# A change to a kernel

A Trainium2 kernel in Tile. Each change is traced through the code before it is run; then its result is given, and at the end why.

## The inputs

From the reference program:

~~~python
kernel_name = 'mk_adj_preln_d4_adj_512_44c83b'
~~~

The reference program's inputs, by name, type and shape:

~~~text
x: float32 [3327, 512]
adj: int32 [3327, 3327]
L0_gnn_W: float32 [512, 512]
L0_gnn_a_src: float32 [8, 64]
L0_gnn_a_dst: float32 [8, 64]
L1_gnn_W: float32 [512, 512]
L1_gnn_a_l: float32 [4, 128]
L1_gnn_a_r: float32 [4, 128]
L2_gnn_W: float32 [512, 512]
L2_gnn_attn: float32 [1024, 1]
L3_gnn_W: float32 [8, 512, 64]
L3_gnn_a: float32 [8, 128]
~~~

## The kernel

This version passes the check below. Parts that the changes do not touch are left out, as marked.

~~~python
import itertools
from contextlib import ExitStack
import concourse.bass as bass
import concourse.tile as tile
from concourse import mybir
from concourse.ap import dram_disjoint_views
from concourse.masks import make_identity
from concourse._compat import with_exitstack
F32 = mybir.dt.float32
U8 = mybir.dt.uint8
BF16 = mybir.dt.bfloat16
I32 = mybir.dt.int32
AF = mybir.ActivationFunctionType
OP = mybir.AluOpType
AX = mybir.AxisListType
P = 128
SLOPE = 0.2
EPS = 1e-5
TINY = 1e-37
HEADS = [8, 4, 1, 8]
SELF = [True, True, False, False]
ELU = [False, True, True, False]
BANK = 512
KMAX = 40
SEGS = 16
CAPS = [36, 25, 23, 22, 21, 21, 20, 20, 19, 19, 18, 18, 17, 17, 17, 16, 16, 15, 15, 15, 14, 14, 13, 13, 12, 11]
BOOST = 4096.0
FAR = -30000.0
ROW = 528
# ... lines 30 to 36 stand in the diff
    nc = tc.nc
    N, F = adjT.shape[0], x.shape[1]
    NT = (N + P - 1) // P
    KC = F // P
    NL = len(HEADS)
    HF = F // 2
    def rows(t):
        return min(P, N - t * P)
    def width(blks):
        return len(blks) * P
    def split(n):
        cuts = [(NT * i + n - 1) // n for i in range(n + 1)]
        return [list(range(a, b)) for a, b in zip(cuts, cuts[1:])]
    EARLY = 1
    CHUNKS = [split(2), split(2), split(6), split(2)]
    WMAX = max(len(b) for c in CHUNKS for b in c) * P
    const = ctx.enter_context(tc.tile_pool(name="const", bufs=1))
    wpool = ctx.enter_context(tc.tile_pool(name="wpool", bufs=1))
    vpool = ctx.enter_context(tc.tile_pool(name="vpool", bufs=NT + EARLY))
    cpool = ctx.enter_context(tc.tile_pool(name="cpool", bufs=2))
    xpool = ctx.enter_context(tc.tile_pool(name="xpool", bufs=15))
    apool = ctx.enter_context(tc.tile_pool(name="apool", bufs=3))
    mpool = ctx.enter_context(tc.tile_pool(name="mpool", bufs=4))
    epool = ctx.enter_context(tc.tile_pool(name="epool", bufs=3))
    work = ctx.enter_context(tc.tile_pool(name="work", bufs=2))
    small = ctx.enter_context(tc.tile_pool(name="small", bufs=4))
    dram = ctx.enter_context(tc.tile_pool(name="dram", bufs=1, space=bass.MemoryType.DRAM))
    ps_o = ctx.enter_context(tc.tile_pool(name="ps_o", bufs=5, space=bass.MemoryType.PSUM))
    ps_t = ctx.enter_context(tc.tile_pool(name="ps_t", bufs=1, space=bass.MemoryType.PSUM))
    ps_v = ctx.enter_context(tc.tile_pool(name="ps_v", bufs=1, space=bass.MemoryType.PSUM))
    ident = const.tile([P, P], F32, name="ident")
    make_identity(nc, ident)
    minus_half = const.tile([P, 1], F32, name="minus_half")
    nc.gpsimd.memset(minus_half, -0.5)
    ones = const.tile([P, 1], F32, name="ones")
    nc.gpsimd.memset(ones, 1.0)
    loops_d = [dram.tile([rows(t), NT * P], U8, name=f"loops_{t}") for t in range(NT)]
    plain_d = [dram.tile([rows(t), NT * P], U8, name=f"plain_{t}") for t in range(NT)]
    x_d = [[x[t * P:t * P + rows(t), :] for t in range(NT)]]
    for l in range(1, NL):
        x_d.append([dram.tile([rows(t), F], F32, name=f"x_{l}_{t}") for t in range(NT)])
    x_d.append([out[t * P:t * P + rows(t), :] for t in range(NT)])
    def first_mask(t, blks):
        p, c0, wd = rows(t), blks[0] * P, width(blks)
        a = epool.tile([P, WMAX], I32, name="a", tag="e")
        real = min(N - c0, wd)
        nc.sync.dma_start(a[:p, :real], adjT[t * P:t * P + p, c0:c0 + real])
        m = mpool.tile([P, WMAX], U8, name="m")
        nc.vector.tensor_scalar(m[:p, :real], a[:p, :real], 0.0, None, OP.is_gt)
        if real < wd:
            nc.gpsimd.memset(m[:p, real:wd], 1)
        if t in blks:
            d0 = t * P - c0
            dg = work.tile([P, P], U8, name="dg")
            nc.vector.tensor_copy(dg[:p, :p], m[:p, d0:d0 + p])
            loop = work.tile([P, P], F32, name="loop")
            nc.vector.tensor_tensor(loop[:p, :p], a[:p, d0:d0 + p], ident[:p, :p], OP.add)
            nc.vector.tensor_scalar(m[:p, d0:d0 + p], loop[:p, :p], 0.0, None, OP.is_gt)
            nc.sync.dma_start(plain_d[t][:, t * P:t * P + p], dg[:p, :p])
            if d0:
                nc.sync.dma_start(plain_d[t][:, c0:t * P], m[:p, :d0])
            if d0 + p < wd:
                nc.sync.dma_start(plain_d[t][:, t * P + p:c0 + wd], m[:p, d0 + p:wd])
        else:
            nc.sync.dma_start(plain_d[t][:, c0:c0 + wd], m[:p, :wd])
        nc.sync.dma_start(loops_d[t][:, c0:c0 + wd], m[:p, :wd])
        return m
    def load_mask(l, t, blks):
        p, c0, wd = rows(t), blks[0] * P, width(blks)
        m = mpool.tile([P, WMAX], U8, name="m")
        nc.sync.dma_start(m[:p, :wd], (loops_d if SELF[l] else plain_d)[t][:, c0:c0 + wd])
        return m
    class Layer:
        def __init__(self, l):
            self.l, self.H, self.D = l, HEADS[l], F // HEADS[l]
            H, D = self.H, self.D
            self.DV = D + 1 if H > 1 else D
            self.w = wpool.tile([P, KC, 2, HF + 8], F32, name="w")
            for s in range(2):
                nc.scalar.dma_start(self.w[:, :, s, :HF],
                                    ws[l][:, s * HF:(s + 1) * HF].rearrange("(k p) n -> p k n", p=P))
            for s in range(2):
# ... lines 119 to 121 left out
                for k in range(KC):
# ... lines 123 to 126 left out
                    nc.vector.tensor_reduce(self.w[:, k, s, HF:HF + H],
                                            prod.rearrange("p (h d) -> p h d", d=D), AX.X, OP.add)
# ... lines 129 to 134 left out
        def project(self, t, xt):
# ... lines 136 to 151 left out
            if not SELF[l]:
                nc.vector.tensor_reduce(self.hs[:, t, :], hT[:, :, :p], AX.X, OP.add)
            pv = ps_v.tile([P, 2, BANK], F32, name="pv")
# ... lines 155 to 175 left out
        def targets(self, tiles):
            H = self.H
            n = len(tiles) * H
            flat = work.tile([P, P], F32, name="flat")
            nc.gpsimd.tensor_copy(flat[:, :n].rearrange("p (t h) -> p t h", h=H),
                                  self.ab[:, tiles[0]:tiles[-1] + 1, 0, :H])
# ... lines 182 to 185 left out
            nc.sync.dma_start(self.aT[tiles[0] * H:tiles[0] * H + n, :], aTs[:n])
# ... lines 187 to 192 left out
        def mean(self):
            hm = small.tile([P, KC], F32, name="hm")
            nc.vector.tensor_reduce(hm, self.hs.rearrange("p t k -> p k t"), AX.X, OP.add)
            nc.vector.tensor_scalar(hm, hm, 1.0 / N, None, OP.mult)
            pv = ps_v.tile([P, 2, BANK], F32, name="pv")
# ... lines 198 to 204 left out
    def elu(y, r, wd):
# ... lines 206 to 210 left out
        nc.vector.scalar_tensor_tensor(th[:r, :wd], neg[:r, :wd], 1.0, th[:r, :wd], OP.add, OP.mult)
        nc.vector.scalar_tensor_tensor(y[:r, :wd], y[:r, :wd], 0.0, th[:r, :wd], OP.max, OP.add)
    def attend(L, blks, heads, per_bank, xs, us, mean, first):
        l, H, D, DV = L.l, L.H, L.D, L.DV
        wd = width(blks)
        arows = [L.target_row(h, blks) for h in heads]
        every = [(h, b) for h in heads for b in blks]
        slots = [every[i:i + per_bank] for i in range(0, len(every), per_bank)]
        po = [ps_o.tile([P, BANK], F32, name="po") for _ in slots]
# ... lines 220 to 224 left out
        for t in range(NT):
            p = rows(t)
            m = first_mask(t, blks) if first else load_mask(l, t, blks)
            for h, arow in zip(heads, arows):
                e = epool.tile([P, WMAX], F32, name="e")
                nc.scalar.activation(e[:p, :wd], arow[:p, :wd], AF.Relu, bias=-1.0,
                                     scale=L.ab[:p, t, 1, h:h + 1])
                nc.vector.scalar_tensor_tensor(e[:p, :wd], e[:p, :wd], 1.0, m[:p, :wd], OP.add, OP.mult)
                if acc is not None:
                    nc.vector.scalar_tensor_tensor(acc[:p, :wd], e[:p, :wd], L.c[:p, t, h:h + 1],
                                                   acc[:p, :wd], OP.mult, OP.add)
                for b in blks:
                    o, o0 = where[h, b]
                    e0 = (b - blks[0]) * P
                    dst, mov = o[:, o0:o0 + DV], L.vs[t][:p, h * DV:(h + 1) * DV]
# ... lines 240 to 246 left out
        if acc is not None:
            den1 = ps_v.tile([P, 2, BANK], F32, name="pv")
# ... lines 249 to 251 left out
        for o, slot in zip(po, slots):
# ... lines 253 to 267 left out
            for i, (h, b) in enumerate(slot):
# ... lines 269 to 271 left out
                if ELU[l]:
                    y = work.tile([P, F], F32, name="y")
                    nc.vector.tensor_scalar(y[:r, :D], num, rden[:r, i:i + 1], None, OP.mult)
                    if not SELF[l]:
                        nc.vector.scalar_tensor_tensor(y[:r, :D], mean[:r, h * D:(h + 1) * D], us[b][:r],
                                                       y[:r, :D], OP.mult, OP.add)
                    elu(y, r, D)
                    nc.vector.tensor_add(xc, xc, y[:r, :D])
                else:
                    nc.vector.scalar_tensor_tensor(xc, num, rden[:r, i:i + 1], xc, OP.mult, OP.add)
# ... lines 282 to 285 left out
    L = Layer(0)
    for tiles in CHUNKS[0]:
        for t in tiles:
            L.project(t, load_x(0, t))
        L.targets(tiles)
    for l in range(NL):
        H = L.H
        nxt = Layer(l + 1) if l + 1 < NL else None
        mean = None if SELF[l] else L.mean()
        group = 2 if H == 8 else 1
        per_bank = BANK // L.DV - (1 if H == 8 else 0)
        late = []
        for ci, blks in enumerate(CHUNKS[l]):
            xs = {b: load_x(l, b) for b in blks}
            us = {b: small.tile([P, 1], F32, name="u", bufs=NT) for b in blks} if not SELF[l] else {}
            for h0 in range(0, H, group):
                attend(L, blks, range(h0, h0 + group), per_bank, xs, us, mean, l == 0 and h0 == 0)
            for b in blks:
                r = rows(b)
                if not SELF[l] and not ELU[l]:
                    nc.vector.scalar_tensor_tensor(xs[b][:r], mean[:r], us[b][:r], xs[b][:r], OP.mult, OP.add)
# ... lines 307 to 318 left out
        L = nxt
# ... lines 320 to 322 left out
class Weights:
# ... lines 324 to 338 left out
    def fold(self):
# ... lines 340 to 342 left out
        s, k = self.left.pop(0)
# ... lines 344 to 346 left out
        nc.vector.tensor_reduce(self.w[:, k, s, HF:HF + self.H],
                                prod.rearrange("p (h d) -> p h d", d=self.D), AX.X, OP.add)
# ... lines 349 to 358 left out
def rooted(nc, ve, small, half=None):
# ... lines 360 to 365 left out
    nc.vector.tensor_scalar(rstd.bitcast(I32), ve.bitcast(I32), -0.5, float(0x5F3759DF), OP.mult, OP.add)
    for _ in range(3):
# ... lines 368 to 370 left out
        nc.vector.tensor_scalar(r2, q, 1.5, rstd, OP.add, OP.mult)
# ... lines 372 to 383 left out
def projected(nc, W, hT, ps_v):
    KC = hT.shape[1]
    HF = KC * P // 2
    pv = ps_v.tile([P, 2, BANK], F32, name="pv")
# ... lines 388 to 409 left out
class Slots:
# ... lines 411 to 420 left out
    def __init__(self, pool, NT):
        self.parts = [self.Part(pool, "a", [(18, NT)]), self.Part(pool, "b", [(1, 18), (0, 1)])]
    def __call__(self, t, k, twice=False, count=1):
        for p in self.parts:
# ... lines 425 to 429 left out
def tile_gat_stack(ctx: ExitStack, tc: tile.TileContext, x, adj, adjT, ws, avs, out):
# ... lines 431 to 433 left out
    NT = NP // P
# ... lines 435 to 446 left out
    late = ctx.enter_context(tc.tile_pool(name="late", bufs=1))
    L = late.tile([P, NT, KMAX], F32, name="L")
    low = late.tile([P, NT, P], F32, name="low")
    spare = late.tile([P, 2, slots.parts[1].columns], F32, name="spare")
    with ExitStack() as c1:
        once = c1.enter_context(tc.tile_pool(name="once", bufs=1))
# ... lines 453 to 464 left out
        fixed = ps_k.tile([P, BANK], F32, name="fixed")
# ... lines 466 to 472 left out
        part = once.tile([P, NT], F32, name="part")
# ... lines 474 to 503 left out
        def counted(t, top):
            kept = small.tile([P, KMAX], F32, name="kept")
            nc.scalar.activation(kept, top, AF.Relu)
            nc.scalar.activation(L[:, t, :], kept, AF.Copy, scale=-1.0, bias=float(NP))
# ... lines 508 to 510 left out
        def sorted_in(t):
            nonlocal sofar, count
            nc.vector.tensor_scalar(o[:, t, :], bins, held[:, t:t + 1], None, OP.is_equal)
            pn = ps_n.tile([P, BANK], F32, name="pn", bufs=1)
            nc.tensor.matmul(pn[:, :BINS], upper, o[:, t, :], start=True, stop=False)
            nc.tensor.matmul(pn[:, :BINS], ident, sofar, start=False, stop=True)
            count = ps_n.tile([P, BANK], F32, name="count", bufs=1)[:, :BINS]
# ... lines 518 to 523 left out
        def placed(t, pn):
            junk = small.tile([P, BINS], F32, name="junk")
            nc.vector.scalar_tensor_tensor(junk, pn[:, :BINS], 1.0, o[:, t, :], OP.mult, OP.mult,
                                           accum_out=part[:, t:t + 1])
# ... lines 528 to 538 left out
        def check():
            nc.vector.tensor_scalar(L[:, :, 0], L[:, :, 0], BOOST, None, OP.add)
            m1 = small.tile([P, NT], F32, name="m1", bufs=2)
            nc.vector.tensor_tensor(m1, held, total, OP.not_equal)
            nc.vector.tensor_reduce(wrong[:, 0:1], m1, AX.X, OP.add)
            m1 = small.tile([P, NT], F32, name="m1", bufs=2)
            nc.vector.tensor_tensor(m1, own, L[:, :, 0], OP.not_equal)
            nc.vector.tensor_reduce(wrong[:, 1:2], m1, AX.X, OP.add)
# ... lines 547 to 555 left out
        count, pieces, last, normed = None, [], None, None
        with tc.manual_schedule(engines={mybir.EngineType.Pool, mybir.EngineType.DVE}):
            for t in range(NT):
# ... lines 559 to 564 left out
                if t == 1:
                    W = Weights(nc, wpool, work, 0, ws, avs)
# ... lines 567 to 571 left out
                for g in range(SEGS):
                    nc.vector.max(cand[:, g * 8:(g + 1) * 8], key[:, g * SEG:(g + 1) * SEG])
                    if g == SEGS // 2 and last is not None:
                        last()
                        last = None
                    elif g > 0 and pieces:
                        pieces.pop(0)()
# ... lines 579 to 585 left out
                if t > 0:
                    last = then
# ... lines 588 to 595 left out
            pieces[4:4] = [last]
            for piece in [*pieces, check, then]:
                piece()
        with tc.manual_schedule(engines={mybir.EngineType.Pool, mybir.EngineType.PE,
                                         mybir.EngineType.DVE, mybir.EngineType.Activation}):
            nc.vector.tensor_tensor_scan(base[:, 1:], ones[:, :BINS], count, 0.0, OP.mult, OP.add)
            nc.vector.tensor_mul(o, o, base[:, :BINS].unsqueeze(1).to_broadcast([P, NT, BINS]))
            rank = small.tile([P, NT], F32, name="rank", bufs=1)
            nc.vector.tensor_reduce(rank, o, AX.X, OP.add)
            nc.vector.tensor_add(rank, rank, part)
# ... lines 606 to 608 left out
            nc.vector.tensor_scalar(hi, rank, 1.0 / P, -(P - 1) / 2.0 / P, OP.mult, OP.add)
            nc.vector.tensor_scalar(hi, hi, ROUND, -ROUND, OP.add, OP.add)
            lo = small.tile([P, NT], F32, name="lo", bufs=1)
            nc.vector.scalar_tensor_tensor(lo, hi, -float(P), rank, OP.mult, OP.add)
            junk = small.tile([P, BINS], F32, name="junk")
            nc.vector.tensor_tensor(junk, base[:, :BINS], limit, OP.is_gt)
            nc.vector.tensor_reduce(wrong[:, 2:3], junk, AX.X, OP.add)
            pn = ps_n.tile([P, BANK], F32, name="pn", bufs=1)
# ... lines 617 to 620 left out
            for i, part_ in enumerate(slots.parts):
                t0, t1 = min(b[0] for b in part_.blocks), max(b[1] for b in part_.blocks)
                high = fixed[:, 304:512] if i == 0 else ps_k.tile([P, BANK], F32, name="high")
# ... lines 624 to 627 left out
                if i == 0:
                    (_, _, k, _), = part_.blocks
                    every = once.tile([P, NT, n], F32, name="every")
                    nc.vector.tensor_tensor(every.rearrange("p t (h k) -> p t h k", k=k),
                                            L[:, :, :k].unsqueeze(2).to_broadcast([P, NT, t1 - t0, k]),
                                            high.unsqueeze(3).to_broadcast([P, NT, t1 - t0, k]), OP.mult)
                pi = ps_i.tile([P, BANK], F32, name="pi")
                for t in range(NT):
# ... lines 636 to 638 left out
                    else:
                        rhs = spare[:, t % 2, :]
                        for b0, b1, k, c in part_.blocks:
                            nc.vector.tensor_tensor(
                                rhs[:, c:c + (b1 - b0) * k].rearrange("p (t k) -> p t k", k=k),
                                L[:, t, :k].unsqueeze(1).to_broadcast([P, b1 - b0, k]),
# ... lines 645 to 650 left out
    with cond.Else():
        tile_gat_lists(tc, x, adj, ws, avs, out, ident, half, slots, L, low, spare, tabx, tabs)
@with_exitstack
def tile_gat_lists(ctx: ExitStack, tc: tile.TileContext, x, adj, ws, avs, out, ident, half, slots, L, low, spare, tabx, tabs):
    nc = tc.nc
    NP, F = x.shape
    NT = NP // P
# ... lines 658 to 664 left out
    before = ctx.enter_context(ExitStack())
# ... lines 666 to 669 left out
    wide = 3 * P
    found = dram.tile([NP, ND * P // 4], I32, name="found")
    masks = dram.tile([ND // 3, NT, P, wide // 4], I32, name="masks")
# ... lines 673 to 677 left out
    L, low, spare = [t.rearrange("p a b -> p (a b)") for t in (L, low, spare)]
    def gather(out_, table, which):
        nc.gpsimd.indirect_dma_start(out=out_, out_offset=None, in_=table,
                                     in_offset=bass.IndirectOffsetOnAxis(ap=which, axis=0))
    waiting = []
    def scatter():
        while waiting:
            dst, t, rows = waiting.pop(0)
            nc.gpsimd.indirect_dma_start(out=dst, out_offset=bass.IndirectOffsetOnAxis(ap=slots(t, 0), axis=0),
                                         in_=rows, in_offset=None)
    class Tile:
        def __init__(self, l, t, W):
            self.l, self.t, self.W = l, t, W
            first = GROUP - 1 if l == 0 else GROUP
            self.k0 = [0] + list(range(first, CAPS[t], GROUP))
            self.own = first - 1 if l == 0 else 0
# ... lines 694 to 711 left out
        def scored(self, i):
# ... lines 713 to 715 left out
            if i == 0:
                self.po = pools["o"].tile([P, BANK], F32, name="bank")
                pw = next(scores)
                K = CAPS[t]
                self.wt, self.s = pw[:, :K * 8].rearrange("p (k h) -> p k h", h=8), pw[:, K * 8:K * 8 + H]
                nc.vector.tensor_copy(self.s, g[:, n, F:F + H] if self.l == 0 else g[:, 0, F // 2:F // 2 + H])
            z = small.tile([P, GROUP, 8], F32, name="z")[:, :n, :H]
            nc.vector.tensor_tensor(z, g[:, :n, ROW - 8:ROW - 8 + H],
                                    self.s.unsqueeze(1).to_broadcast([P, n, H]), OP.add)
# ... lines 725 to 731 left out
        def group(self, i):
# ... lines 733 to 735 left out
            if H == 1:
                for q in range(n):
# ... lines 738 to 742 left out
                    else:
                        nc.vector.scalar_tensor_tensor(acc, v, w, acc, OP.mult, OP.add)
                return
            m = pools["m"].tile([P, GROUP, F], F32, name="m")
# ... lines 747 to 754 left out
        def divisors(self):
            H, K = HEADS[self.l], CAPS[self.t]
            den = self.den = small.tile([P, 8], F32, name="den")
            nc.vector.tensor_reduce(den[:, :H], self.wt[:, :K, :H].rearrange("p k h -> p h k"), AX.X, OP.add)
            nc.vector.tensor_scalar_max(den[:, :H], den[:, :H], TINY)
            nc.vector.reciprocal(den[:, :H], den[:, :H])
        def means(self):
            H, den = HEADS[self.l], self.den
            if H == 1:
                self.y = next(ys)
                nc.vector.tensor_scalar(self.y, self.po, den[:, 0:1], None, OP.mult)
                return
            self.y = self.po
            y = self.y.rearrange("p (h d) -> p h d", h=H)
            nc.vector.tensor_tensor(y, y, den[:, :H].unsqueeze(2).to_broadcast([P, H, F // H]), OP.mult)
# ... lines 770 to 775 left out
        def added(self):
            y, xt = self.y, xs[self.t]
            if ELU[self.l]:
                nc.vector.scalar_tensor_tensor(y, self.ex, -1.0, y, OP.add, OP.max)
            if self.W is None:
                nc.vector.tensor_add(xt, xt, y)
                waiting.append((out_v[self.t], self.t, xt))
                return
            total = small.tile([P, 1], F32, name="total")
            nc.vector.scalar_tensor_tensor(xt, y, 1.0, xt, OP.mult, OP.add, accum_out=total)
            self.nm = small.tile([P, 1], F32, name="nm")
            nc.vector.tensor_scalar(self.nm, total, -1.0 / F, None, OP.mult)
# ... lines 788 to 794 left out
        def root(self):
            if self.W is not None:
                ve = small.tile([P, 1], F32, name="ve")
                nc.vector.tensor_scalar(ve, self.squares, 1.0 / F, EPS, OP.mult, OP.add)
                self.rstd = rooted(nc, ve, small, half if HEADS[self.l] == 1 else None)
        def turn(self):
            if self.W is not None:
                self.pt = turned(nc, self.xn, ident, pools["t"])
        def cut(self):
            if self.W is not None:
                self.hT = cut(nc, self.pt, work)
        def project(self):
            if self.W is not None:
                self.pv = projected(nc, self.W, self.hT, ps_v)
        def rows(self):
            if self.W is not None:
                v = scaled(nc, self.pv, self.rstd, work)
                nc.sync.dma_start(tabs[(self.l + 1) % 2][self.t * P:(self.t + 1) * P, :], v)
        def ends(self, s):
            b = s + 1 if ELU[self.l] else s
            for d, place, piece in [(s + 1, "scored", self.bent), (b, "last", self.added),
                                    (b + 1, "scored", self.centre), (b + 1, "last", self.root),
                                    (b + 2, "first", self.turn), (b + 2, "last", self.cut),
                                    (b + 3, "last", self.project), (b + 5 - (HEADS[self.l] == 1), "scored", self.rows),
                                    (b + 5, "last", scatter)]:
                later(d, place, piece)
        def finish(self, s):
            a = s if HEADS[self.l] == 1 else s + 2
            later(s, "last", self.divisors)
            later(a, "last", self.means)
            self.ends(a)
    class Mask:
        def __init__(self, t):
            self.t, self.k0 = t, [0]
        def fetch(self):
            self.a = low.bitcast(I32)
            gather(self.a, adj, slots(self.t, 0))
        def scored(self, i):
            pass
        def group(self, i):
            self.m = pools["m"].tile([P, GROUP, F], F32, name="m").rearrange("p q n -> p (q n)").bitcast(BF16)[:, :NP]
            nc.scalar.activation(self.m, self.a, AF.Copy)
        def turn(self, c0, c1):
            def piece():
                self.pt = pools["t"].tile([P, 8 * P], BF16, name="pt")
                for c in range(c0, c1):
                    nc.tensor.transpose(self.pt[:, (c - c0) * P:(c - c0 + 1) * P], self.m[:, c * P:(c + 1) * P], ident_b)
            return piece
        def keep(self, c0, c1):
            def piece():
                u = L.bitcast(U8)[:, c0 * P:c1 * P]
                nc.scalar.activation(u, self.pt[:, :(c1 - c0) * P], AF.Copy)
                n = P // 4
                nc.sync.dma_start(found.rearrange("(j p) c -> p j c", p=P)[:, c0:c1, self.t * n:(self.t + 1) * n],
                                  u.bitcast(I32).rearrange("p (j c) -> p j c", c=n))
            return piece
        def finish(self, s):
            for i, c0 in enumerate(range(0, NT, 7)):
                c1 = min(c0 + 7, NT)
                later(s + 1 + i, "first", self.turn(c0, c1))
                later(s + 1 + i, "last", self.keep(c0, c1))
    class Ranked:
        def __init__(self, j):
            self.j, self.k0 = j, [0]
        def fetch(self):
            n = ND * P // 4
            rows = spare[:, self.j % 3 * n:(self.j % 3 + 1) * n].bitcast(I32)
            gather(rows, found, slots(self.j, 0))
            nc.sync.dma_start(masks[:, self.j, :, :].rearrange("s p c -> p s c"),
                              rows.rearrange("p (s c) -> p s c", c=wide // 4))
        def scored(self, i):
            pass
        group = finish = scored
    class Whole(Tile):
        def means(self):
            self.y = low[:, self.t % 3 * F:(self.t % 3 + 1) * F]
            nc.vector.tensor_scalar(self.y, self.po, self.den, None, OP.mult)
    class Wholes:
        def __init__(self, l, W):
            self.l, self.tiles = l, [Whole(l, t, W) for t in range(ND)]
            self.s = pools["e"].tile([P, ND], F32, name="s", bufs=1)
            for t in range(ND):
# ... lines 877 to 883 stand in the diff
                nc.tensor.matmul(pa[:, q, :], self.s[:, 3 * p + q:3 * p + q + 1].to_broadcast([P, P]), ident,
                                 start=True, stop=True)
            nc.scalar.activation(self.a[p], pa[:, :3, :], AF.Exp, scale=1.0 - SLOPE)
        def load(self, p, j):
            v = self.v[p, j] = pools["e"].tile([P, ROW], F32, name="ve", bufs=4)
            nc.sync.dma_start(v, tabs[self.l % 2][j * P:(j + 1) * P, :])
            mk = self.mk[p, j] = pools["e"].tile([P, wide], U8, name="mk", bufs=3)
            nc.sync.dma_start(mk.bitcast(I32), masks[p, j])
        def weights(self, p, j):
            if p == ND // 3:
                return
            b, c, mc = [t[:, j:j + 1] for t in (self.b, self.c, self.mc)]
            if p == 0:
                d = self.v[p, j][:, ROW - 8:ROW - 7]
                nc.scalar.activation(b, d, AF.Exp)
                nc.scalar.activation(c, d, AF.Exp, scale=SLOPE)
                nc.scalar.activation(mc, c, AF.Copy, scale=-1.0)
# ... lines 901 to 918 stand in the diff
            for q in range(3):
                tl = self.tiles[3 * p + q]
                if j == 0:
                    tl.po = pools["w"].tile([P, BANK], F32, name="whole")
                nc.tensor.matmul(tl.po.rearrange("p (s m) -> p s m", s=2), e[:, q * P:(q + 1) * P],
                                 v.rearrange("p (s m) -> p s m", s=2)[:, :, :F // 2],
                                 start=(j == 0), stop=(j == NT - 1))
        def divisors(self, p):
            self.pd = pools["t"].tile([P, F // P, P], F32, name="pt")
            for q in range(3):
                nc.tensor.matmul(self.pd[:, 0, q:q + 1], self.a[p][:, q * P:(q + 1) * P], one, start=True, stop=True)
        def means(self, p):
            den = small.tile([P, 3], F32, name="den3")
            nc.vector.reciprocal(den, self.pd[:, 0, :3])
            for q in range(3):
                tl = self.tiles[3 * p + q]
                tl.den = den[:, q:q + 1]
                tl.means()
        def place(self, n):
            per = n // (ND // 3)
            for p in range(ND // 3):
                s0 = p * per
                later(s0 - 4 if p else -1, "first", lambda p=p: self.targets(p))
                for j in range(NT):
                    s = s0 + j * (per - 2) // NT
                    later(max(s - 3, -1), "first", lambda p=p, j=j: self.load(p, j))
                    if (p, j) == (0, 0):
# ... lines 946 to 955 stand in the diff
        def __call__(self, n):
            for b in self.buffers:
                if b[1] + n <= b[0].shape[1]:
                    b[1] += n
                    return b[0][:, b[1] - n:b[1]]
    class Several:
        def __init__(self, l, n, W):
            self.l, self.n, self.H, self.D = l, n, HEADS[l], F // HEADS[l]
            self.Q = Q = self.H // 2
            self.DV = DV = self.D + 1
            self.tiles = [Tile(l, t, W) for t in range(n)]
            room = Room(low, L, spare, *([pools["e"].tile([P, 8 * BANK], F32, name="room", bufs=1)] if n > 1 else []))
            self.a = room(self.H * n * P).rearrange("p (h c) -> p h c", h=self.H)
            y = self.a.rearrange("p h c -> p (h c)")[:, -n * F:]
            self.y = [y[:, q * F:(q + 1) * F] for q in range(n)]
            self.e = [room(Q * n * P).rearrange("p (h c) -> p h c", h=Q) for _ in range(2)]
            self.c, self.b = [room(NT * Q * 2).rearrange("p (j h) -> p j h", j=NT) for _ in range(2)]
            self.vs = [room((Q + (self.H == 8)) * DV) for _ in range(2)]
            self.v = [room(ROW // 2) for _ in range(3)]
            self.mk = [room(n * P // 4).bitcast(U8) for _ in range(3)]
            self.s = room(n * 8).rearrange("p (t h) -> p t h", h=8)
            for t in range(n):
                nc.sync.dma_start(self.s[:, t, :self.H],
                                  tabs[l % 2][t * P:(t + 1) * P, F // 2:F // 2 + self.H])
            self.per = BANK // DV - (self.H == 8)
        def begin(self):
            if self.H == 8:
                for vs in self.vs:
                    nc.scalar.activation(vs[:, self.Q * self.DV:], ident[:, :self.DV], AF.Copy, scale=0.0)
            for q in range(self.n):
                for h0 in range(0, self.H, 4):
                    pa = pools["r"].tile([P, self.n, BANK], F32, name="r")[:, 0, :].rearrange("p (h c) -> p h c", c=P)
                    for h in range(4):
                        nc.tensor.matmul(pa[:, h, :], self.s[:, q, h0 + h:h0 + h + 1].to_broadcast([P, P]), ident,
                                         start=True, stop=True)
                    nc.scalar.activation(self.a[:, h0:h0 + 4, q * P:(q + 1) * P], pa, AF.Exp, scale=1.0 - SLOPE)
        def load(self, u):
            if u < 2 * NT:
                i, j = divmod(u, NT)
                c0 = (1 - i) * (ROW // 2)
                nc.sync.dma_start(self.v[u % 3], tabs[self.l % 2][j * P:(j + 1) * P, c0:c0 + ROW // 2])
                nc.sync.dma_start(self.mk[u % 3].bitcast(I32), masks[0, j, :, :self.n * P // 4])
        def weights(self, u):
            if u == 2 * NT:
                return
            i, j = divmod(u, NT)
            n, Q, H, D = self.n * P, self.Q, self.H, self.D
            if i == 0:
                d = self.v[u % 3][:, ROW // 2 - 8:ROW // 2 - 8 + H]
                nc.scalar.activation(self.b[:, j, :], d, AF.Exp, scale=1.0 - SLOPE)
                nc.scalar.activation(self.c[:, j, :], d, AF.Exp, scale=SLOPE)
            r = pools["r"].tile([P, self.n, BANK], F32, name="r").rearrange("p a b -> p (a b)")
            self.r = r[:, :Q * n].rearrange("p (h c) -> p h c", h=Q)
            for h in range(Q):
                g = (1 - i) * Q + h
                nc.scalar.activation(self.r[:, h, :], self.a[:, g, :], AF.Relu, bias=-1.0,
                                     scale=self.b[:, j, g:g + 1])
        def features(self, u):
            if u == 2 * NT:
                return
            i, j = divmod(u, NT)
            Q, D = self.Q, self.D
            vs = self.vs[u % 2].rearrange("p (h d) -> p h d", d=self.DV)
            c = self.c[:, j, (1 - i) * Q:(2 - i) * Q]
            for h in range(Q):
                nc.scalar.activation(vs[:, h, :D], self.v[u % 3][:, h * D:(h + 1) * D], AF.Copy, scale=c[:, h:h + 1])
            nc.scalar.activation(vs[:, :Q, D], c, AF.Copy)
        def masked(self, u):
            Q, n = self.Q, self.n * P
            nc.vector.scalar_tensor_tensor(self.e[u % 2], self.r, 1.0,
                                           self.mk[u % 3].unsqueeze(1).to_broadcast([P, Q, n]), OP.add, OP.mult)
        def products(self, u):
            Q, DV = self.Q, self.DV
            j, e, vs = u % NT, self.e[u % 2], self.vs[u % 2]
            if j == 0:
                self.po = [pools["w"].tile([P, BANK], F32, name="whole") for _ in range(0, self.n * Q, self.per)]
                for o in self.po:
                    nc.tensor.matmul(o, ident, zero.to_broadcast([P, BANK]), start=True, stop=False,
                                     skip_group_check=True)
            for q in range(self.n):
                for h in range(Q):
                    o, o0 = self.where(q, h)
                    dst, mov = o[:, o0:o0 + DV], vs[:, h * DV:(h + 1) * DV]
                    if self.H == 8:
                        dst, mov = twice(dst, self.per * DV - o0), twice(mov, (Q - h) * DV)
                    nc.tensor.matmul(dst, e[:, h, q * P:(q + 1) * P], mov, start=False, stop=(j == NT - 1),
                                     skip_group_check=True)
        def where(self, q, h):
            i = q * self.Q + h
            return self.po[i // self.per], i % self.per * self.DV
        def means(self, i):
            Q, D, DV = self.Q, self.D, self.DV
            for q, tl in enumerate(self.tiles):
                tl.y = self.y[q]
                y = tl.y[:, (1 - i) * (F // 2):(2 - i) * (F // 2)].rearrange("p (h d) -> p h d", d=D)
                h = 0
                while h < Q:
                    o, o0 = self.where(q, h)
                    n = min(Q - h, self.per - o0 // DV)
                    part = o[:, o0:o0 + n * DV].rearrange("p (h d) -> p h d", d=DV)
                    den = small.tile([P, 8], F32, name="den")
                    nc.vector.reciprocal(den[:, :n], part[:, :, D])
                    nc.vector.tensor_tensor(y[:, h:h + n, :], part[:, :, :D],
                                            den[:, :n].unsqueeze(2).to_broadcast([P, n, D]), OP.mult)
                    h += n
        def place(self, s0, s1):
            later(s0 - 1, "first", self.begin)
            for u in range(3):
                later(s0 - 1, "first", lambda u=u: self.load(u))
            later(s0 - 1, "scored", lambda: (self.weights(0), self.features(0)))
            for u in range(2 * NT):
                s = s0 + u * (s1 - s0) // (2 * NT)
                later(s, "first", lambda u=u: self.masked(u))
                later(s, "scored", lambda u=u: (self.weights(u + 1), self.features(u + 1), self.load(u + 3)))
                later(s + 1, "first", lambda u=u: self.products(u))
                if u % NT == NT - 1:
                    later(s + 1, "last", lambda u=u: self.means(u // NT))
            for q in range(self.n):
                self.tiles[q].ends(s + 1 + 2 * q)
    at = {}
    def later(s, place, piece):
        at.setdefault((s, place), []).append(piece)
    out_v = dram_disjoint_views(out, NT)
    ctx.enter_context(tc.manual_schedule(engines={mybir.EngineType.Pool, mybir.EngineType.PE,
                                                  mybir.EngineType.DVE, mybir.EngineType.Activation}))
    order = list(reversed(range(NT)))
    ys = itertools.cycle([low[:, 3 * F:4 * F], low[:, 4 * F:5 * F]])
    W = None
    following = Weights(nc, wpool, work, 1, ws, avs)
    for l in range(NL):
        W, following = following, None
        if l == NL - 1:
            before.close()
        with ExitStack() as c2:
            def pool(name, bufs, **kw):
                return c2.enter_context(tc.tile_pool(name=f"{name}{l}", bufs=bufs, **kw))
            psum = dict(space=bass.MemoryType.PSUM)
            whole = HEADS[l] == 1
            pools = {"o": pool("ps_o", 1 if whole else 2, **psum)}
            if l < NL - 1:
                pools.update(t=pool("ps_t", 1, **psum))
# ... lines 1097 to 1103 stand in the diff
                if DENSE[l]:
                    pools.update(w=pool("ps_w", l // 3 + 1, **psum), r=pool("ps_r", 1, **psum))
                    if DENSE[l] > 1:
                        pools.update(e=pool("epool", 1))
                    wholes = Several(l, DENSE[l], W)
                    pw = pools["p"].tile([P, BANK], F32, name="pw")
            if DENSE[l]:
                scores = itertools.cycle([pw[:, :BANK // 2], pw[:, BANK // 2:]])
            else:
                scores = itertools.cycle([pools["p"].tile([P, BANK], F32, name="pw") for _ in range(2)])
            tiles = [Tile(l, t, W) for t in order if t >= DENSE[l]]
            steps = [(tl, i) for tl in tiles for i in range(len(tl.k0))]
            if l == 0:
                for t in range(ND):
                    steps.insert(18 + 10 * t, (Mask(t), 0))
                steps[-8:] = [s for i, step in enumerate(steps[-8:]) for s in (step, (Ranked(i), 0))]
                steps += [(Ranked(j), 0) for j in range(8, NT)]
            if whole:
                wholes.place(len(steps) - 8)
            elif DENSE[l]:
                wholes.place(0, len(steps) - 8)
            at_end = len(steps) + 12
            fetched = 0
            for s in range(-1, at_end):
                def do(place):
                    for piece in at.pop((s, place), []):
                        piece()
                while fetched < min(len(steps), s + LOOK):
                    steps[fetched][0].fetch()
                    fetched += 1
                do("first")
                if s + 1 < len(steps):
                    steps[s + 1][0].scored(steps[s + 1][1])
                do("scored")
                if 0 <= s < len(steps):
                    tl, i = steps[s]
                    tl.group(i)
                    if i == len(tl.k0) - 1:
                        tl.finish(s)
                do("last")
                if s == 16 and l + 2 < NL:
                    following = Weights(nc, wpool, work, l + 2, ws, avs)
                if l == 0 and s in (0, 1, 2):
                    for _ in range(3):
                        W.fold()
                if s >= 24 and s % 4 == 0 and following is not None:
                    following.fold()
            scatter()
            assert not at
def kernel(x, adj, L0_gnn_W, L0_gnn_a_src, L0_gnn_a_dst, L1_gnn_W, L1_gnn_a_l, L1_gnn_a_r, L2_gnn_W,
           L2_gnn_attn, L3_gnn_W, L3_gnn_a):
    import numpy as np
    import concourse.bacc as bacc
    from concourse.bass_utils import run_bass_kernel_spmd
    def pair(a, b):
        return np.ascontiguousarray(np.stack([np.asarray(a).reshape(-1), np.asarray(b).reshape(-1)]))
    W0, W3 = np.asarray(L0_gnn_W), np.asarray(L3_gnn_W)
    a2, a3 = np.asarray(L2_gnn_attn), np.asarray(L3_gnn_a)
    F, d3 = W0.shape[1], W3.shape[2]
    N = np.asarray(x).shape[0]
    pad = -N % P
    lists = np.pad(np.asarray(adj), ((0, pad), (0, pad)))
    lists[N:, N:] = np.eye(pad, dtype=lists.dtype)
    arrays = {
        "x": np.pad(np.asarray(x), ((0, pad), (0, 0))),
        "adj": lists,
        "adjT": np.ascontiguousarray(np.asarray(adj).T),
        "w0": np.ascontiguousarray(W0.T),
        "w1": np.asarray(L1_gnn_W),
        "w2": np.asarray(L2_gnn_W),
        "w3": np.ascontiguousarray(W3.transpose(1, 0, 2)).reshape(F, -1),
        "a0": pair(L0_gnn_a_src, L0_gnn_a_dst),
        "a1": pair(L1_gnn_a_l, L1_gnn_a_r),
        "a2": pair(a2[:F], a2[F:]),
        "a3": pair(a3[:, :d3], a3[:, d3:]),
    }
    arrays = {f"in_{k}": np.ascontiguousarray(v) for k, v in arrays.items()}
    nc = bacc.Bacc("TRN2", target_bir_lowering=False, num_devices=1)
    aps = {k: nc.dram_tensor(k, v.shape, mybir.dt.from_np(v.dtype), kind="ExternalInput").ap()
           for k, v in arrays.items()}
# ... lines 1184 to 1189 left out
~~~

## The check

Each version is built for the chip and then run in the instruction-level simulator with its race detector on. The run must end, and the outputs must be finite and agree with the reference within bounds. A version can fail by a data race, a semaphore race, a deadlock, NaN or inf, wrong values, a read of memory that it has not written, or a refusal by the build. The simulator fills memory that was never written with NaN and refuses most reads of bytes that still belong to an earlier tile. Tile gives a tile its slot at its first write; tiles of one tag take their slots in the order in which the code first writes them, while other ready work may be reordered; a deadlock over slots is found when the kernel is built. The race detector takes semaphore waits and drains, with what follows from them, as order. Queue order serves between TensorE's matmuls and transposes, except in the row-tile case below; on another engine it does not order a compute instruction's write after an earlier compute instruction's read, whatever the distance. It also counts as data races, when nothing orders them, two engines on one PSUM bank and 32-partition quadrant, reads included; two matmuls from different row tiles of one tiling mode into one bank and quadrant; and two Pool instructions in which different Q7 cores both read or both write the same 16 partitions, the cores being counted from each operand's start partition. A wait on an engine's compute instruction covers its earlier compute instructions. Most reads of SBUF or PSUM bytes last written under another tensor's name are refused, padding included.

## Change 1, to the kernel above

~~~diff
--- before.py
+++ after.py
@@ -30,7 +30,6 @@
 GROUP = 4
 DENSE = [0, 1, 9, 2]
 ND = max(DENSE)
-SUMS = 4
 ROUND = 1.5 * 2.0 ** 23
 @with_exitstack
 def tile_gat_dense(ctx: ExitStack, tc: tile.TileContext, x, adjT, ws, avs, out):
@@ -877,7 +876,7 @@
                 nc.sync.dma_start(self.s[:, t:t + 1], tabs[l % 2][t * P:(t + 1) * P, F // 2:F // 2 + 1])
             self.b, self.c, self.mc = [pools["e"].tile([P, NT], F32, name=n, bufs=1) for n in ("b", "c", "mc")]
             self.a = [low[:, 5 * F + p % 2 * wide:5 * F + (p % 2 + 1) * wide] for p in range(ND // 3)]
-            self.v, self.e, self.mk, self.r = {}, {}, {}, {}
+            self.v, self.e, self.mk, self.r, self.pairs, self.parts = {}, {}, {}, {}, {}, {}
         def targets(self, p):
             pa = pools["t"].tile([P, F // P, P], F32, name="pt")
             for q in range(3):
@@ -901,18 +900,25 @@
             r = self.r[p, j] = pools["o"].tile([P, wide], F32, name="r")
             nc.scalar.activation(r, self.a[p], AF.Relu, scale=b, bias=mc)
         def masked(self, p, j):
-            i = j % SUMS
-            if i == 0:
-                four = pools["e"].tile([P, 1 + SUMS, wide], F32, name="em", bufs=2)
-                if j > 0:
-                    self.added(four[:, 0, :], self.four[:, j == SUMS:, :])
-                self.four = four
-            self.e[p, j] = self.four[:, 1 + i, :]
+            if j % 2 == 0:
+                self.two = pools["e"].tile([P, 2, wide], F32, name="em", bufs=3)
+            self.e[p, j] = self.two[:, j % 2, :]
             nc.vector.scalar_tensor_tensor(self.e[p, j], self.r.pop((p, j)), self.c[:, j:j + 1],
                                            self.mk.pop((p, j)), OP.add, OP.mult)
-            if j == NT - 1:
-                self.added(self.a[p], self.four[:, :i + 2, :])
-        def added(self, out_, parts):
+            if j % 2:
+                self.pairs[p, j // 2] = self.two
+        def paired(self, p, i):
+            if i == 0:
+                self.parts[p] = pools["e"].tile([P, 3, wide], F32, name="parts", bufs=2)
+            two = self.pairs.pop((p, i))
+            nc.gpsimd.tensor_tensor(self.parts[p][:, 1 + i % 2, :], two[:, 0, :], two[:, 1, :], OP.add)
+        def added(self, p, i):
+            parts = self.parts[p][:, i < 2:2 + i % 2, :]
+            if i == NT // 2 - 1:
+                out_ = self.a[p]
+            else:
+                self.parts[p] = pools["e"].tile([P, 3, wide], F32, name="parts", bufs=2)
+                out_ = self.parts[p][:, 0, :]
             nc.vector.tensor_reduce(out_, parts.rearrange("p j c -> p c j"), AX.X, OP.add)
         def products(self, p, j):
             e, v = self.e.pop((p, j)), self.v.pop((p, j))
@@ -946,10 +952,15 @@
                         later(-1, "scored", lambda: self.weights(0, 0))
                     later(s, "first", lambda p=p, j=j: (self.masked(p, j), self.weights(*divmod(p * NT + j + 1, NT))))
                     later(s + 1, "first", lambda p=p, j=j: self.products(p, j))
-                later(s + 1, "first", lambda p=p: self.divisors(p))
-                later(s + 2, "last", lambda p=p: self.means(p))
+                    if j % 2:
+                        i = j // 2
+                        later(s + 1, "first", lambda p=p, i=i: self.paired(p, i))
+                        if i % 2 or j == NT - 1:
+                            later(s + 2, "last", lambda p=p, i=i: self.added(p, i))
+                later(s + 3, "first", lambda p=p: self.divisors(p))
+                later(s + 3, "last", lambda p=p: self.means(p))
                 for q in range(3):
-                    self.tiles[3 * p + q].ends(s + 2 + q)
+                    self.tiles[3 * p + q].ends(s + 3 + q)
     class Room:
         def __init__(self, *buffers):
             self.buffers = [[b, 0] for b in buffers]
@@ -1097,7 +1108,7 @@
             if whole:
                 pools.update(w=pool("ps_w", 3, **psum), e=pool("epool", 1))
                 wholes = Wholes(l, W)
-                pw = pools["e"].tile([P, BANK], F32, name="pw", bufs=1)
+                pw = L[:, :BANK]
             else:
                 pools.update(m=pool("mpool", 3))
                 pools.update(p=pool("ps_p", 1 if DENSE[l] else 2, **psum))
~~~

### Trace

1. The diff, in order.
 - `SUMS` goes.
 - `Wholes` gains the dicts `pairs` and `parts`.
 - `masked` now makes `em` as [P, 2, 384] F32 with 3 bufs, one per two `j`.
 - New `paired`: a Pool add of the two halves of an `em` tile into row `1 + i % 2` of a `parts` tile ([P, 3, 384], 2 bufs).
 - `added` becomes a DVE reduce of `parts` rows into row 0 of a fresh `parts` tile, or into `self.a[p]` at the end.
 - `place` queues `paired` and `added`. `divisors` moves from s+1 to s+3, `means` from s+2 to s+3, and `ends` moves one step later.
 - `pw` for the H == 1 layer becomes `L[:, :BANK]`.

2. Shapes. `CAPS` has 26 entries. With F = 512, `low` is used to 5F + 2·384 = 3328 = 26·128, so NT = 26. Pairs run i = 0..12, and NT//2 - 1 = 12, so the last pair (j = 25) takes the `out_ = self.a[p]` branch. NT is even, so no half-filled `em` tile is left over. `SUMS` has no printed user remaining.

3. `pw` in `L`: `L` is flattened to 26·40 = 1040 columns, so 512 fit. Each half is 256 columns. The list tiles have t >= 9 with K at most 19, so 19·8 + 8 = 160 columns are used. `scored` writes `self.s` with `tensor_copy` before it is read. Other printed uses of `L` in this function are the masks of layer 0 and the `Room` of layers 1 and 3. They access the same tile, whose dependencies are tracked. Nothing in the printed layer 2 code shares it.

4. Space. Before: `em` 2·5·1536 = 15360 B and `pw` 2048 B, 17408 in all. After: `em` 3·2·1536 = 9216 and `parts` 2·3·1536 = 9216, 18432 in all. Growth is 1024 B per partition. The other pools are partly left out, so the total cannot be formed.

5. The Pool operands are F32 in SBUF, all starting at partition 0. The Trainium skill's GPSIMD page gives core k its own 16 partitions for ordinary compute, so Q7 cores do not cross here. GpSimd touches no PSUM: `two` and `parts` both come from `pools["e"]`. Legal.

6. Step counts for layer 2. The 17 list tiles have ceil(CAP/4) groups each: six with 5, nine with 4, two with 3, so 72 steps. `wholes.place(64)` gives per = 21, and s = s0 + j·19//26. For j = 1, 3, 5, 7, 9, 11, 13, 15, 17, ..., 25 the offsets are 0, 2, 3, 5, 6, 8, 9, 10, 12, ..., 18.

7. Does moving `divisors` make the single-buffer `pt` tag deadlock against `turn`? `divisors` falls at 21, 42, 63. List turns fall at finish + 3: 5, 8, 12, 16, 20, 24, 28, 32, 36, 40, 44, 49, 54, 59, 64, 69, 74. Whole turns fall at 24–26, 45–47, 66–68. None meets a `divisors` step. At step 24 two turns share the step, and their cuts follow in the same insertion order, so the first cut frees the slot for the second turn. No cycle appears there.

8. Are the `whole` banks (3 bufs) free in time? `means(p)` is at s0 + 21 "last". `products(p+1, 0)` is at s0 + 22 "first". The read of `tl.po` precedes the next write in code order. The last `ends` begins at 65 and reaches scatter at 71, inside `at_end` = 84. This closes.

9. `em` with 3 bufs: tile i reuses the slot of tile i-3. Its readers are `products` and `paired` of j up to 2i-5, queued at offset(2i-5)+1, while `masked(2i)` comes at offset(2i), which is at least three steps after offset(2i-5). The readers are issued first.

10. Now `paired` against `added` over the `parts` dict. `paired(i)` is called at offset(2i+1)+1 "first", and `added(i)` at offset(2i+1)+2 "last". The rebinding `self.parts[p] = ...tile(...)` happens inside `added`. Is it always done before `paired(i+1)` picks its tile? By hand for p = 0:
 - step 1 first: `paired(0)` creates T0 and writes row 1.
 - step 3 first: `paired(1)` writes T0 row 2.
 - step 4 first: `paired(2)` (j = 5, 3+1) still sees T0 and writes row `1 + 2 % 2` = 1 over pair 0.
 - step 4 last: `added(1)` reads `[:, 1:3]` of T0, now pairs 2 and 1, and writes T1 row 0.
 
 Pair 0 is lost from the denominator. The driver runs `do("first")` before `do("last")`, so this is fixed by code order. Tracked dependencies faithfully order the overwrite before the reduce.

11. Middle trips.
 - step 6 first: `paired(3)` writes T1 row 2.
 - step 7 first: `paired(4)` (j = 9, 6+1) writes T1 row 1.
 - step 7 last: `added(3)` reads T1 rows 0..2, all written, and writes T2 row 0.
 - step 9 first: `paired(5)` writes T2 row 2.
 - step 10 first: `paired(6)` (j = 13, 9+1) writes T2 row 1.
 - step 10 last: `added(5)` reads T2 and creates T3, writing row 0.
 - step 11 first: `paired(7)` (j = 15, 10+1) writes T3 row 2.
 - step 12 last: `added(7)` reads `parts[:, 0:3]` of T3.

12. Who wrote row 1 of T3 by then? `paired(6)` put its sum in T2. `paired(8)` (j = 17, offset 12) comes only at step 13 first. No writer of T3 row 1 exists before `added(7)`. T3 takes the buffer of T1 under 2 bufs, so those bytes still belong to T1, holding pair 4. The `tensor_reduce` covers the row, and the simulator refuses such a read.

13. Slot cycles on `parts`: T3's first write needs T1's readers finished, and the only reader is `added(3)`, already issued. No deadlock precedes the read. Pool and DVE accesses meet on tracked tiles, so no race is seen.

14. Ranking. The lost pair 0 would give a wrong denominator, but that shows only at the output comparison. The stale row of T3 at step 12 is met during the run and is certain from the fixed schedule. The 1 KiB growth remains a minor unseen risk at the build. The forecast is a refused read of another tile's bytes in `added(0, 7)`.

Verdict before the run: it reads memory that it has not written, or goes out of bounds (chance of passing: 3 in 100).

### Result

The version read memory that it had not written, or went out of bounds.

~~~text
RuntimeError: Attempt to read data for sbuf tensor parts_40155 (id: 6075) accessed memory that's potentially conflicting with
  - parts_39839 (line 920, id: 6020)
~~~

## Trying a fix

Step 12 found it: `parts_40155` is T3, whose row 1 is unwritten when `added(7)` reads it, and `parts_39839`, made at line 920, is T1 in the same buffer. Keying each tile by `i // 2`, made at first use, also cures step 10's overwrite.

~~~diff
--- before.py
+++ after.py
@@ -908,16 +908,17 @@
             if j % 2:
                 self.pairs[p, j // 2] = self.two
+        def sums(self, p, k):
+            if (p, k) not in self.parts:
+                self.parts[p, k] = pools["e"].tile([P, 3, wide], F32, name="parts", bufs=2)
+            return self.parts[p, k]
         def paired(self, p, i):
-            if i == 0:
-                self.parts[p] = pools["e"].tile([P, 3, wide], F32, name="parts", bufs=2)
             two = self.pairs.pop((p, i))
-            nc.gpsimd.tensor_tensor(self.parts[p][:, 1 + i % 2, :], two[:, 0, :], two[:, 1, :], OP.add)
+            nc.gpsimd.tensor_tensor(self.sums(p, i // 2)[:, 1 + i % 2, :], two[:, 0, :], two[:, 1, :], OP.add)
         def added(self, p, i):
-            parts = self.parts[p][:, i < 2:2 + i % 2, :]
+            parts = self.parts.pop((p, i // 2))[:, int(i < 2):2 + i % 2, :]
             if i == NT // 2 - 1:
                 out_ = self.a[p]
             else:
-                self.parts[p] = pools["e"].tile([P, 3, wide], F32, name="parts", bufs=2)
-                out_ = self.parts[p][:, 0, :]
+                out_ = self.sums(p, i // 2 + 1)[:, 0, :]
             nc.vector.tensor_reduce(out_, parts.rearrange("p j c -> p c j"), AX.X, OP.add)
         def products(self, p, j):
~~~

Pairs 2k and 2k+1 now always share tile k, and the carried sum goes to row 0 of tile k+1, whichever of `paired` and `added` runs first. Tile k+2 is first written after `added(2k+1)` has read tile k, so two buffers suffice without a slot cycle. Space is unchanged. What remains is a fault the refused read hid, in the later `divisors`, the `pt` slot or `pw` in `L`; the schedule shows none. Chance of passing: 88 in 100.

The patched version passed the check.

The run confirms that the refused read is gone and that the outputs agree with the reference, so pair 0 is in the denominator again. It does not test the two faults apart, nor the pop against keeping the entry, and the patched version was not run on a chip. The patch cures the fault: the Pool adds, both buffers of `parts` and the schedule of `place` stay, and nothing is given up.

## Why change 1 failed

The check decides the case: the simulator refuses most reads of bytes that still belong to an earlier tile, this `tensor_reduce`'s among them. That row 1 of T3 has no writer follows from the code. Before the change, `masked` both filled `self.four` and moved it on, so no other piece could pick the wrong tile. The code shows a chip would be harmed too (not run): stale sums enter the softmax denominator, and pair 0 was already overwritten at schedule step 4.

The trace in hindsight. Trace steps 10 and 12 decided it, and their offsets, schedule steps and rows recount correctly. Trace step 3 is false in "160 columns are used": the slice ends at `K * 8 + H` with H = 1, so 153; it still fits 256. Trace step 8 is false in "The last `ends` begins at 65": that holds for the whole tiles only, since the last list tile finishes at step 71 and reaches scatter at 77, still inside 84. Trace step 4 left the space total open and trace step 7 leaned on the left-out `cut`. The patched version keeps the same pools and schedule, which settles both for the check.

To carry over. When a change queues the producer and the reducer of a rotating accumulator at different steps, list by hand, in the order in which the calls are made, which tile object each call picks. Then confirm that every row reduced was written in that same tile.
